# A change to a kernel

A Trainium2 kernel in raw Bass. Each change is traced through the code before it is run; then its result is given, and at the end why.

## The inputs

From the reference program:

~~~python
kernel_name = 'mk_vit_tower_d1_tok_img256_r4_ec7b78'
~~~

The reference program's inputs, by name, type and shape:

~~~text
x: float32 [16, 1, 128, 512]
L0_tok_W: float32 [64, 64]
L0_tok_b: float32 [64]
L0_tok_pos_embed: float32 [1, 1024, 64]
L0_attn_edge_index: int32 [2, 16384]
L0_attn_edge_attr: float32 [16384, 3]
L0_attn_Wq: float32 [64, 64]
L0_attn_bq: float32 [64]
L0_attn_Wk: float32 [64, 64]
L0_attn_bk: float32 [64]
L0_attn_Wv: float32 [64, 64]
L0_attn_bv: float32 [64]
L0_attn_Wo: float32 [64, 64]
L0_attn_bo: float32 [64]
L0_attn_We: float32 [3, 8]
L0_attn_be: float32 [8]
L0_ffn_router_w: float32 [8, 64]
L0_ffn_w1: float32 [8, 64, 64]
L0_ffn_b1: float32 [8, 64]
L0_ffn_w2: float32 [8, 64, 64]
L0_ffn_b2: float32 [8, 64]
~~~

## The kernel

This version passes the check below. Parts that the changes do not touch are left out, as marked.

~~~python
import concourse.bass as bass
from concourse import mybir
from contextlib import ExitStack
F32 = mybir.dt.float32
BF16 = mybir.dt.bfloat16
I32 = mybir.dt.int32
ALU = mybir.AluOpType
ACT = mybir.ActivationFunctionType
AX = mybir.AxisListType
P = 128
NB = 16
T = 1024
D = 64
H = 8
HD = D // H
NCH = T // P
E = 16384
EC = E // P
NX = 8
EPS = 1e-5
POWER_BITS = 255 << 23
BANK = 512
# ... lines 23 to 27 left out
HALF_ROWS = 64
BIAS_ROW = PART_ROWS
SHIFT_ROW = PART_ROWS + PARTS
SCORE_ROWS = SHIFT_ROW + PARTS
QUADS = 2 * 2 * NCH
SIDE_QUADS = (15,)
SIDES = len(SIDE_QUADS)
EXPS = [(q, half) for q in range(QUADS) for half in range(2) if not (half and q in SIDE_QUADS)]
EXP_OF = {place: k for k, place in enumerate(EXPS)}
BLOCKS = len(EXPS)
HALF_BLOCKS = EXP_OF[QUADS // 2, 0]
# ... lines 39 to 41 left out
PROB_BUFS = 8
EVAC_SLOTS = {8 * g + 7 + LAG: g for g in range(3)}
LAST_EVAC_SLOT = LAG - 1
AUX_SLOTS = {0: ("side_0", 0), 1: ("side_1", 0), 2: ("qk0", 0), 4: ("qk0", 1), 5: ("out_proj", 0), 7: ("out_proj",
# ... lines 46 to 52 stand in the diff
POST = ["out_proj", "router", "combine_t"]
FIRST_STEPS = ["embed_0", "embed_1", "norm_t_0", "qk0", "qk1", "v", "sq", "norm_t_1"]
FIRST_DRAINS = ["embed_0", "embed_1", "qk0", "qk1", "v", "sq", "norm_t_1"]
CENTRE_SLOT, SCALE_SLOT, SPLIT_SLOT, SHIFT_SLOT, LEAD_SLOT, NORM_SLOT = 8, 10, 14, 20, 24, 25
ROUTER_EXP_BLOCK = 39
PAIRS = NX // 2
# ... lines 59 to 64 stand in the diff
SPREAD_UNIT, CENTRE_UNIT, SCALE_UNIT, ADD_UNIT = 6, 7, 8, 9
ROUTER_UNIT = 21
# ... lines 67 to 79 left out
LOG2E, LOWEST_POWER = 1.4426950408889634, -126.0
ROUNDER = 1.5 * 2.0 ** 23 + 127.0
POWER_TERMS = (1.0000000716547632, -0.6931469670642797, 0.24022119723443014, -0.055507132741090856,
# ... lines 83 to 88 left out
    if slot not in AUX_SLOTS:
# ... lines 90 to 100 left out
def aux_count(b, step):
    return aux_before(b) + aux_order(b).index(step) + 1
# ... lines 103 to 108 left out
def attention(nc, pool, io, psum, scratch, out):
    H_all, ident, ident_bf = (pool[k] for k in ("H_all", "ident", "ident_bf"))
    q_parts_d, k_parts_d, fb_d = (scratch[k] for k in ("q_parts", "k_parts", "fb"))
    x2_d, cT_d, h2_d, xn_d = (scratch[k] for k in ("x2", "cT", "h2", "xn"))
    comb_d = scratch["comb"]
    ctx = ExitStack()
    with ctx:
        def sb(name, shape, dt):
            return ctx.enter_context(nc.sbuf_tensor(name, shape, dt))
        def sem(name):
            return ctx.enter_context(nc.semaphore(name))
# ... lines 120 to 155 left out
        w1 = sb("w1", [P, PAIRS, P], F32)
# ... lines 157 to 161 left out
        b2_rows = sb("b2_rows", [P, 2, D], BF16)
        spread = sb("spread", [P, PAIRS, P], BF16)
# ... lines 164 to 196 left out
        rq_turned = sb("rq_turned", [32, 32], F32)
        rq_top = sb("rq_top", [1, 1], F32)
# ... lines 199 to 205 stand in the diff
        oT = sb("oT", [P, BANK // 32, 32], F32)
        o_inv = sb("o_inv", [P, BANK // 32], F32)
# ... lines 208 to 212 left out
        def exps_through(b, q):
            return exp_at(b, q, 0 if q in SIDE_QUADS else 1) + 1
        def values_before(n):
            return QUADS * (n // BLOCKS) + EXPS[n % BLOCKS][0] + 1
        o_acc = psum[:, 6 * BANK:7 * BANK]
        aux = psum[:, 7 * BANK:8 * BANK]
# ... lines 219 to 236 left out
        aux_filled = sem("aux_filled")
        aux_drained = sem("aux_drained")
# ... lines 239 to 260 left out
        pv_done = sem("pv_done")
# ... lines 262 to 280 left out
        prep_chain = sem("prep_chain")
# ... lines 282 to 290 stand in the diff
        fb_chain = sem("fb_chain")
# ... lines 292 to 299 left out
        SIDE_CHAIN = 8
# ... lines 301 to 304 left out
        def by_half(rows):
            return rows.rearrange("p (t c) d -> p t c d", t=2)
        def by_chunk(bank):
            return bank.rearrange("p (c t e) -> p t c e", t=2, e=D)
        def alone(eng):
            eng.sem_inc(stood_alone, 1)
# ... lines 311 to 313 left out
        def sync_steps(sp):
            def load_x(bp):
                sp.dma_start(xT[:, :], io["xT"][bp, :, :]).then_inc(x_loaded, 16)
            def store_parts(eng, bp, hgs, stored):
                eng.wait_ge(parts_ready, bp + 1)
                for hg in hgs:
                    q_rows = slice(hg * 32, hg * 32 + 32)
                    k_rows = slice(D + hg * 32, D + hg * 32 + 32)
                    slot = 0
# ... lines 323 to 343 left out
            def load_x2(bq):
                sp.wait_ge(x2_stored, 16 * QUARTERS * (bq + 1))
                if bq:
                    sp.wait_ge(aux_filled, aux_count(bq, "router"))
                sp.dma_start(x2T[:, :], x2_d[bq]).then_inc(x2_loaded, 16)
# ... lines 349 to 360 left out
            def load_normal(n):
                sp.wait_ge(xn_stored, 16 * QUARTERS * (n - 1))
                if n == 2:
                    sp.wait_ge(first_filled, FIRST_STEPS.index("v") + 1)
                else:
                    sp.wait_ge(aux_filled, aux_count(n - 3, "v"))
                sp.dma_start(xnT[:, n % 2, :], xn_d[n]).then_inc(xn_loaded, 16)
            def store_combine(bq):
                sp.dma_start(cT_d[bq, :, :], cT[:, :]).then_inc(cT_stored, 16)
# ... lines 370 to 372 left out
            def load_rows(hg):
                pairs = slice(2 * hg, 2 * hg + 2)
                for par in range(2):
                    r = slice(HALF_ROWS * par, HALF_ROWS * par + PART_ROWS)
                    for dst, src in ((QA, q_parts_d[hg]), (KA, k_parts_d[hg])):
                        rows = src.rearrange("a (d h t) i -> t (a d) h i", h=2, t=2)
                        sp.dma_start(dst[r, pairs, :], rows[par]).then_inc(aug_loaded[hg], 16)
# ... lines 380 to 394 left out
        def pool_steps(g):
            def prep_rstd(bp):
                g.wait_ge(var_ready, bp + 1)
                g.tensor_tensor(rstd[:, :], ve[:, :], neg_half[:, :], ALU.pow).then_inc(rstd_ready, 1)
            def prep_rq(bp):
                g.wait_ge(rq2_ready, bp + 1)
                g.tensor_tensor(rq[0:H, 0:1], rq2[:, :], half[:, :], ALU.pow).then_inc(rq_ready, 1)
            def copy_v(hg):
                hs = slice(4 * hg, 4 * hg + 4)
                src = v_new[:, :, 32 * hg:32 * hg + 32].rearrange("p c (h d) -> p c h d", d=HD)
                g.tensor_copy(VA[:, :, hs, 0:HD], src).then_inc(va_ready, 1)
            def add_bo(b):
                g.wait_ge(xn_made, b + 1)
# ... lines 408 to 438 stand in the diff
                def link(ins):
                    count[0] += 1
                    ins.then_inc(sem, 1)
                    v.wait_ge(sem, base + count[0])
# ... lines 443 to 445 left out
            def measure(src, stats_, link):
# ... lines 447 to 449 left out
                alone(v)
            def spread_of(stats_, mv_, ve_, link, ready):
# ... lines 452 to 454 left out
                v.tensor_scalar(ve_[:, :], mv_[:, :, 1], EPS, None, ALU.add).then_inc(ready, 1)
# ... lines 456 to 471 left out
            def lead_step(step, n, filled, st, bank=aux, full=aux_filled, free=aux_drained, freed=None):
                freed = freed or filled
                v.wait_ge(full, filled)
                if step == "embed":
                    st["lead"] = chain(lead_chain, LEAD_CHAIN * n, LEAD_CHAIN)
                    v.tensor_tensor(by_half(H_all[:, ds(n * NCH, NCH), :]), by_chunk(bank), by_half(posb[:, :, :]),
                                    ALU.add).then_inc(free, 1)
# ... lines 479 to 483 left out
            def normalise(n):
                scales = rstd[:, :].rearrange("p (t c) -> p t c", t=2).unsqueeze(3).broadcast_to([P, 2, NCH // 2, D])
                v.wait_ge(rstd_ready, n + 1)
                v.tensor_tensor(xn[:, :, :, :].rearrange("p c t d -> p t c d"), by_half(centred[:, :, :]), scales,
                                ALU.mult).then_inc(xn_made, 1)
# ... lines 489 to 501 left out
            def prep_step(step, bp, filled, st, bank=aux, full=aux_filled, free=aux_drained, freed=None):
# ... lines 503 to 508 left out
                if step in ("qk0", "qk1"):
                    n = int(step[-1])
                    v.tensor_scalar(qk[:, n * BANK:(n + 1) * BANK], bank, b_qk[:, 0:1], scale_qk[:, 0:1],
                                    ALU.add, ALU.mult).then_inc(free, 1)
                if step == "v":
                    if later(bp):
                        v.wait_ge(va_ready, 2 * bp)
                    v.tensor_tensor(by_half(v_new[:, :, :]), by_chunk(bank),
                                    b_v[:, :].unsqueeze(1).unsqueeze(1).broadcast_to([P, 2, NCH // 2, D]),
                                    ALU.add).then_inc(free, 1)
                elif step == "qk1":
                    v.wait_ge(free, freed)
                    split_high(bp, link)
                elif step == "sq":
                    v.reduce_max(sq_max[:, :], bank, AX.X).then_inc(free, 1)
                    v.wait_ge(free, freed)
                    alone(v)
                    square_bounds(link)
            def side_step(step, b, filled):
# ... lines 528 to 548 stand in the diff
                    for hg in range(2):
                        v.wait_ge(aug_loaded[hg], 16 * AUG_DMAS * bp)
                    alone(v)
                v.tensor_scalar(shift_row[:, :], minus_ones[:, :], rq[0:H, 0:1], -RQ_CLIP, ALU.mult,
                                ALU.max).then_inc(shift_ready, 1)
            def flag_of(bp, st):
# ... lines 555 to 560 left out
            def split_high(bp, link):
# ... lines 562 to 566 left out
                v.tensor_tensor(squares[:, :], qk_parts[:, 0, :], qk_parts[:, 0, :],
                                ALU.mult).then_inc(squares_ready, 1)
                link(v.tensor_tensor(qk_rest[:, :], qk[:, :], qk_parts[:, 0, :], ALU.subtract))
            def split_low(link):
                link(v.tensor_copy(qk_parts[:, 1, :], qk_rest[:, :]))
                v.tensor_tensor(qk_parts[:, 2, :], qk_rest[:, :], qk_parts[:, 1, :],
                                ALU.subtract).then_inc(parts_ready, 1)
            def square_bounds(link):
# ... lines 575 to 577 left out
                v.tensor_tensor(q_sq_max[:, :], sq_max[0:H, :], sq_moved[:, 0:1], ALU.max)
                link(v.tensor_tensor(k_sq_max[:, :], sq_moved[:, 1:2], sq_moved[:, 2:3], ALU.max))
# ... lines 580 to 586 stand in the diff
            def h1_rows(c):
                return h1[:, :, :] if c is None else h1[:, c, :]
            def measure_tokens(chunks, st):
                for c in chunks:
                    last = v.bn_stats(p_stats[:, c, :], h1_rows(c))
                if NCH - 1 in chunks:
                    st["plink"](last)
                    alone(v)
# ... lines 595 to 598 left out
            def scale_tokens(bq):
                v.wait_ge(p_rstd_ready, bq + 1)
                for t in range(2):
                    last = v.tensor_tensor(x2[:, t, :, :, :].rearrange("p h c k -> p c h k"),
                                           by_half(p_centred[:, :, :])[:, t].rearrange("p c (h k) -> p c h k", h=2),
                                           p_rstd[:, :].rearrange("p (t c) -> p t c", t=2)[:, t].unsqueeze(2).unsqueeze(3)
                                           .broadcast_to([P, NCH // 2, 2, 32]), ALU.mult)
# ... lines 606 to 622 left out
            def post_step(step, bq, filled, st):
# ... lines 624 to 628 left out
                if step == "out_proj":
                    v.wait_ge(bo_added, bq + 1)
                    v.tensor_tensor(by_half(h1[:, :, :]), by_chunk(aux), by_half(hq), ALU.add).then_inc(aux_drained, 1)
                    v.wait_ge(aux_drained, filled)
                elif step == "router":
                    v.transpose(logits_by[:, :], aux[:, 0:P]).then_inc(aux_drained, 1)
                    v.wait_ge(aux_drained, filled)
# ... lines 636 to 640 left out
                    v.tensor_tensor(logits[:, :, :].rearrange("p (c t) e -> p c t e", t=2), raw,
                                    by_t.unsqueeze(3).broadcast_to([P, NCH // 2, 2, NX]),
                                    ALU.subtract).then_inc(logits_ready, 1)
                else:
                    if later(bq):
                        v.wait_ge(cT_stored, 16 * bq)
                    v.tensor_copy(in_columns(cT[:, :]), in_tokens(aux.bitcast(BF16)[:, 0:BANK])).then_inc(aux_drained, 1)
# ... lines 648 to 703 left out
        def tensor_steps(pe):
            def aux_step(step, n, drained, part=None, aux=aux, filled=aux_filled):
                halves = (0, 1) if part is None else (part,)
                chunks = [c for c in range(NCH // 2) if c // 2 in halves]
                if drained and 0 in halves:
                    pe.wait_ge(aux_drained, drained)
# ... lines 710 to 720 left out
                elif step in ("qk0", "qk1"):
                    rows = slice(D * int(step[-1]), D * int(step[-1]) + D)
                    if step == "qk0" and n >= 2:
                        pe.wait_ge(xn_loaded, 16 * (n - 1))
                    for i in halves:
                        cols = slice(i * BANK // 2, (i + 1) * BANK // 2)
# ... lines 727 to 740 left out
                elif step in SIDE:
# ... lines 742 to 744 left out
                    rows = slice(HALF_ROWS * (h % 2), HALF_ROWS * (h % 2) + SCORE_ROWS)
# ... lines 746 to 767 left out
        with ExitStack() as edge_ctx:
# ... lines 769 to 780 left out
            base = esb("base", [P, EC // 4], I32)
# ... lines 782 to 834 left out
            with nc.Block() as block:
                @block.sync
                def _(sp):
                    load_x, _, first_parts, _, _, _, _, _, _, _, load_rows, load_zeros, _ = sync_steps(sp)
# ... lines 839 to 845 left out
                    sp.wait_ge(first_filled, FIRST_STEPS.index("embed_0") + 1)
# ... lines 847 to 857 left out
                    sp.wait_ge(first_filled, FIRST_STEPS.index("embed_1") + 1)
# ... lines 859 to 864 left out
                def _(act):
                    for t in range(2):
                        rows = slice(t * D, (t + 1) * D)
                        for a, src in enumerate((io["Wq"], io["Wk"])):
                            act.dma_start(w_qk[rows, a, :], src).then_inc(w_loaded, 16)
# ... lines 870 to 893 left out
                    act.wait_ge(first_filled, FIRST_STEPS.index("norm_t_0") + 1)
                    nc.scalar.activation(in_columns(xnT[:, 0, :]), in_tokens(first_bank["norm_t_0"]), ACT.Copy).then_inc(first_turned, 1)
# ... lines 896 to 902 stand in the diff
                    g.iota(exp_bits[:, :], pattern=[[0, 1]], base=1, channel_multiplier=2).then_inc(iotas, 1)
                    for n in range(4):
                        g.wait_ge(iotas, 2 + n)
                        g.iota(base[32 * n:32 * n + 32, :], pattern=[[4, EC // 4]], base=n + 1, channel_multiplier=0
# ... lines 907 to 910 left out
                    g.affine_select(out=ident[:, :], in_=ident[:, :], compare_op=ALU.not_equal, fill=1.0, base=0,
# ... lines 912 to 916 left out
                    prep_rstd(0)
# ... lines 918 to 923 left out
                    prep_rq(0)
                    prep_rstd(1)
# ... lines 926 to 928 left out
                    g.wait_ge(first_drained, FIRST_DRAINS.index("v") + 1)
                    for hg in range(2):
# ... lines 931 to 937 stand in the diff
                    st = {}
                    def place_of(name):
                        return dict(bank=first_bank[name], full=first_filled, free=first_drained,
                                    freed=FIRST_DRAINS.index(name) + 1)
                    def lead_first(step, n):
                        name = f"{step}_{n}"
                        lead_step(step, n, FIRST_STEPS.index(name) + 1, st, **place_of(name))
                    def prep_first(step):
                        prep_step(step, 0, FIRST_STEPS.index(step) + 1, st, **place_of(step))
# ... lines 947 to 977 left out
                    v.tensor_tensor(posb[:, :, :], posb[:, :, :], tok_b[:, :].unsqueeze(1).broadcast_to([P, NCH, D]),
                                    ALU.add).then_inc(const_ready, 1)
# ... lines 980 to 1004 left out
                    v.tensor_scalar(idx[:, :], winp[:, :], -1.0, 0.0, ALU.add, ALU.max).then_inc(idx_ready, 1)
# ... lines 1006 to 1054 left out
                    v.tensor_tensor(bparts[:, 2, :], b_rest[:, :], bparts[:, 1, :],
                                    ALU.subtract).then_inc(bparts_ready, 1)
# ... lines 1057 to 1059 left out
                def _(pe):
# ... lines 1061 to 1081 left out
                    pe.wait_ge(first_drained, FIRST_DRAINS.index("embed_0") + 1)
                    first_step("v", 0)
                    pe.wait_ge(const_ready, 4)
                    pe.wait_ge(first_drained, FIRST_DRAINS.index("qk1") + 1)
# ... lines 1086 to 1096 left out
        first_gelu = sb("first_gelu", [P, 1], F32)
        fb_max = sb("fb_max", [P, FB_UNITS], F32)
# ... lines 1099 to 1106 stand in the diff
        act_h = probs[:, 0:H_BUFS, :]
        gated = probs[:, H_BUFS:2 * H_BUFS, :]
        hid = [psum[:, 2 * BANK * i:2 * BANK * (i + 1)] for i in range(2)]
        wgt = psum[:, 4 * BANK:6 * BANK]
# ... lines 1111 to 1117 stand in the diff
        gelued = sem("m_gelued")
        gated_ready = sem("m_gated")
        summed = sem("m_summed")
# ... lines 1121 to 1125 left out
        TOKEN_LOADS = 16 * 2
        END = aux_before(NB)
        with nc.Block() as block:
            @block.sync
            def _(sp):
# ... lines 1131 to 1133 left out
                def body(b):
# ... lines 1135 to 1148 left out
                    if b:
                        sp.wait_ge(aux_drained, aux_count(b, "combine_t"))
# ... lines 1151 to 1160 left out
                    if b + 3 < NB:
                        sp.wait_ge(aux_filled, aux_count(b, "embed"))
                        load_x(b + 3)
# ... lines 1164 to 1175 stand in the diff
                        sp.wait_ge(comb_stored, 16 * COMB_STORES * (b + 1))
                    if u >= 2 * WEIGHT_BUFS:
# ... lines 1178 to 1189 left out
                def store_half(n):
                    sp.wait_ge(y_taken, NB + n)
                    cols = slice(n * BANK // 2, (n + 1) * BANK // 2)
                    sp.dma_start(out[NB - 1, :, cols], result[:, (NB - 1) % 2, cols]).then_inc(stored[(NB - 1) % 2], 16)
                first_parts(sp, 1)
                load_rows(1)
                for dst, src in ((w2[:, :, :], io["w2"]), (b1[:, :], io["b1"]),
                                 (w1[0:D, :, :].rearrange("k m n -> k (m n)"), io["w1"]),
                                 (w1[D:P, :, :].rearrange("k m n -> k (m n)"), io["w1"])):
# ... lines 1199 to 1206 stand in the diff
                            load_weights(2 * i + 1)
                    body(b)
                for u in range(UNITS):
# ... lines 1210 to 1214 left out
                    if POST_UNITS.get(u - 1) == "combine_t":
                        sp.wait_ge(aux_drained, END + POST.index("combine_t") + 1)
                        store_combine(NB - 1)
# ... lines 1218 to 1225 stand in the diff
                            if b + 2 < NB:
# ... lines 1227 to 1232 left out
                for i in range(2):
# ... lines 1234 to 1240 stand in the diff
                def expert_constants():
                    g.dma_start(b2[:, :], io["b2"]).then_inc(b2_loaded, 16)
                    g.memset(b2_rows[:, :, :], 0.0).then_inc(b2_room, 1)
                    g.memset(spread[:, :, :], 0.0).then_inc(spread_ready, 1)
                    view = spread[:, :, :].rearrange("k m (e n) -> k m e n", e=2)
                    for n in range(2 * PARTS):
                        g.wait_ge(spread_ready, n + 1)
                        row = D * (n // PARTS) + NX * (n % PARTS)
                        g.affine_select(out=view, in_=view, compare_op=ALU.not_equal, fill=1.0, base=-row,
                                        pattern=[[-2, PAIRS], [-1, 2], [0, D]], channel_multiplier=1
# ... lines 1251 to 1254 left out
                    g.tensor_tensor(b2_rest[:, :], b2[:, :], b2_parts[:, 0, :], ALU.subtract).then_inc(b2_split, 1)
# ... lines 1256 to 1258 left out
                    g.tensor_tensor(b2_parts[:, 2, :], b2_rest[:, :], b2_parts[:, 1, :], ALU.subtract).then_inc(b2_split, 1)
                    g.wait_ge(b2_split, 4)
                    g.wait_ge(b2_room, 1)
                    for t in range(2):
                        for part, (lo, hi) in enumerate(COMB_COPIES):
# ... lines 1264 to 1280 stand in the diff
                        prep_rq(b + 1)
                    if b + 2 < NB:
                        prep_rstd(b + 2)
                    if b + 1 < NB:
                        g.wait_ge(aux_drained, aux_count(b, "v"))
# ... lines 1286 to 1291 stand in the diff
                g.wait_ge(b2_placed, 16 * 2 * PARTS)
            @block.scalar
            def _(act):
                def exp_block(n):
                    act.wait_ge(scored, n + 1)
                    if n >= PROB_BUFS:
                        act.wait_ge(pv_done, values_before(n - PROB_BUFS))
# ... lines 1299 to 1324 left out
                def gelu(u):
                    act.wait_ge(hidden, u + 1)
                    if u >= H_BUFS:
                        act.wait_ge(gated_ready, u - H_BUFS + 1)
                    nc.scalar.activation(act_h[:, u % H_BUFS, :], hid[u % 2], ACT.Gelu,
                                         bias=b1[:, u % PAIRS:u % PAIRS + 1]).then_inc(gelued, 1)
                def move(b):
                    act.wait_ge(summed, PAIRS * (b + 1))
                    if b >= Y_BUFS:
                        act.wait_ge(y_taken, b - Y_BUFS + 1)
                    nc.scalar.activation(yT[:, b % Y_BUFS, :], ysum, ACT.Copy).then_inc(yT_moved, 1)
# ... lines 1336 to 1338 left out
                act.wait_ge(pv_done, QUADS * NB - H_BUFS // 2)
                for u in range(UNITS):
                    gelu(u)
                    if u % PAIRS == 3 and u > PAIRS:
                        move(u // PAIRS - 1)
                    if u == ROUTER_UNIT:
# ... lines 1345 to 1351 stand in the diff
                measure_tokens, spread_tokens, centre_tokens, scale_tokens, turn_x2, add_tokens, turn_tokens = tokens_steps
                share_experts, compare_above, compare_equal, break_ties, add_ties, rank_experts = rank_steps
                choose_experts, weigh_experts, part_weights, turn_weights = weigh_steps
                def evacuate(b, g, turn=True):
                    hg, ih = g // 2, g % 2
                    link, close = chain(evac_chain, EVAC_CHAIN * b + EVAC_BASE[g], EVAC_BASE[g + 1] - EVAC_BASE[g])
                    if later(b) or g:
                        v.wait_ge(on_ready, GROUPS * b + g)
                    v.wait_ge(pv_done, QUADS * b + 8 * g + 8)
                    v.transpose(oT[:, :, :].rearrange("p j r -> p (j r)"), o_acc).then_inc(o_evacuated, 1)
                    v.wait_ge(o_evacuated, GROUPS * b + g + 1)
                    alone(v)
# ... lines 1364 to 1380 left out
                def fallback(b, hg, flag):
                    base = 2 * b + hg
                    with v.If(flag != 0):
                        for u in range(FB_UNITS):
                            v.wait_ge(fb_scored, FB_SCORED * base + u + 1)
                            v.tensor_reduce(fb_max[:, u:u + 1], score_buf(u % 2), AX.X, ALU.max,
                                            negate=True).then_inc(fb_maxed, 1)
                        v.wait_ge(fb_scored, FB_SCORED * base + FB_UNITS + 1)
                        v.tensor_copy(fb_rows[:, :], psum[0:FB_UNITS, 4 * BANK:4 * BANK + P]).then_inc(fb_chain, 1)
                        v.wait_ge(fb_chain, FB_CHAIN * base + 1)
                        v.tensor_copy(fb_parts[:, 0, :], fb_rows[:, :]).then_inc(fb_chain, 1)
                        v.wait_ge(fb_chain, FB_CHAIN * base + 2)
                        v.tensor_tensor(fb_rest[:, :], fb_rows[:, :], fb_parts[:, 0, :],
                                        ALU.subtract).then_inc(fb_chain, 1)
                        v.wait_ge(fb_chain, FB_CHAIN * base + 3)
                        v.tensor_copy(fb_parts[:, 1, :], fb_rest[:, :]).then_inc(fb_chain, 1)
                        v.wait_ge(fb_chain, FB_CHAIN * base + 4)
                        v.tensor_tensor(fb_parts[:, 2, :], fb_rest[:, :], fb_parts[:, 1, :],
                                        ALU.subtract).then_inc(fb_maxed, 1)
# ... lines 1400 to 1402 left out
                def body(b):
# ... lines 1404 to 1406 left out
                    for slot in range(QUADS):
# ... lines 1408 to 1419 left out
                        if slot == SHIFT_SLOT and b + 1 < NB:
                            shift_of(b + 1, st)
                            flag_of(b + 1, st)
                        if slot == LEAD_SLOT and b + 2 < NB:
                            lead_centre(b + 2, st)
                        if slot == NORM_SLOT and b + 2 < NB:
                            turn_normal(b + 2)
                        found = step_of(b, slot)
                        if found and is_last(found[0], found[1]):
                            step, _, image = found
                            if step in LEAD:
                                lead_step(step, image, aux_count(b, step), st)
                            elif step in SIDE:
                                side_step(step, image, aux_count(b, step))
                            elif step in PREP:
                                prep_step(step, image, aux_count(b, step), st)
                            else:
                                post_step(step, image, aux_count(b, step), st)
                            if step == "out_proj":
# ... lines 1439 to 1448 stand in the diff
                        if slot == COMBINE_SLOT and b:
                            share_experts(b - 1, st)
# ... lines 1451 to 1455 left out
                        if slot == WEIGH_SLOT and b:
# ... lines 1457 to 1460 left out
                def gate(u):
# ... lines 1462 to 1464 left out
                    else:
                        v.wait_ge(weights, u // 2 + 1)
                    if u >= H_BUFS:
                        v.wait_ge(summed, u - H_BUFS + 1)
                    v.tensor_tensor(gated[:, u % H_BUFS, :], act_h[:, u % H_BUFS, :],
                                    wgt_rows[u // 2 % WEIGHT_BUFS] if u % 2 else wgt, ALU.mult).then_inc(gated_ready, 1)
                def take(b):
# ... lines 1472 to 1475 left out
                    v.tensor_tensor(result[:, b % 2, :], yT[:, b % Y_BUFS, :], m_h2[:, b % 2, :],
                                    ALU.add).then_inc(y_taken, 1)
                def take_half(n):
# ... lines 1479 to 1483 left out
                    cols = slice(n * BANK // 2, (n + 1) * BANK // 2)
                    v.tensor_tensor(result[:, b % 2, cols], last_ysum[n][:, cols], m_h2[:, b % 2, cols],
                                    ALU.add).then_inc(y_taken, 1)
# ... lines 1487 to 1489 left out
                v.wait_ge(pv_done, QUADS * NB)
# ... lines 1491 to 1538 left out
            def _(pe):
# ... lines 1540 to 1558 left out
                def values(b, q):
# ... lines 1560 to 1564 left out
                    if q in SIDE_QUADS:
                        pe.wait_ge(side_done, SIDES * b + SIDE_QUADS.index(q) + 1)
                    for g in range(4):
                        h, ih, jt = head_of(q, g)
                        cols = slice((g % 2) * BANK, (g % 2 + 1) * BANK)
                        aside = g >= 2 and q in SIDE_QUADS
                        weights = side_n[:, cols] if aside else probs[:, exp_at(b, q, g // 2) % PROB_BUFS, cols]
                        last = pe.matmul(o_acc[32 * g:32 * g + 32, :], VA[:, jt, h, :], weights,
                                         start=(jt == 0), stop=(jt == NCH - 1))
                    last.then_inc(pv_done, 1)
                def fallback(b, hg, flag):
                    base = 2 * b + hg
                    with pe.If(flag != 0):
                        if later(b) or hg:
                            pe.wait_ge(exped, BLOCKS * b + HALF_BLOCKS * hg)
                        for u in range(FB_UNITS):
                            if u >= 2:
                                pe.wait_ge(fb_maxed, FB_MAXED * base + u - 1)
# ... lines 1583 to 1589 left out
                        pe.wait_ge(fb_maxed, FB_MAXED * base + FB_UNITS)
# ... lines 1591 to 1594 left out
                    pe.wait_ge(fb_moved, FB_MOVED * (base + 1))
                def body(b):
                    pe.wait_ge(flag_ready, b + 1)
                    flag = pe.value_load(flags[0:1, ds(b, 1)], min_val=0, max_val=1)
                    for q in range(QUADS):
# ... lines 1600 to 1604 left out
                        if found:
                            step, part, image = found
                            aux_step(step, image, aux_count(b, step) - 1, part if step in HALVED else None)
                        if q >= LAG:
                            values(b, q - LAG)
                        elif b:
                            values(b - 1, QUADS + q - LAG)
# ... lines 1612 to 1623 stand in the diff
                    b, m = u // PAIRS, u % PAIRS
                    if u:
# ... lines 1626 to 1632 stand in the diff
                    b, m = u // PAIRS, u % PAIRS
                    pe.wait_ge(gated_ready, u + 1)
                    if m == 0 and b:
# ... lines 1636 to 1642 stand in the diff
                                         gated[:, u % H_BUFS, t * BANK:(t + 1) * BANK], start=False, stop=(m == PAIRS - 1))
                    last.then_inc(summed, 1)
                pe.wait_ge(bparts_moved, 96)
                all_batches(pe, body)
                def sum_last(n, us):
                    b = NB - 1
                    cols = slice(n * BANK // 2, (n + 1) * BANK // 2)
                    for u in us:
                        m = u % PAIRS
                        pe.wait_ge(gated_ready, u + 1)
                        if m == 0 and n == 0:
                            pe.wait_ge(yT_moved, b)
# ... lines 1655 to 1661 stand in the diff
                                             gated[:, u % H_BUFS, rest], start=False, stop=(m == PAIRS - 1))
                    if us[-1] == UNITS - 1:
                        last.then_inc(half_summed, 1)
                pe.wait_ge(experts_loaded, 16 * EXPERT_LOADS)
                values(NB - 1, QUADS - 2)
                hidden_rows(0)
                values(NB - 1, QUADS - 1)
# ... lines 1669 to 1672 left out
                for u in range(0, UNITS - 2, 2):
# ... lines 1674 to 1676 left out
                    if u in POST_UNITS:
                        n = END + POST.index(POST_UNITS[u])
# ... lines 1679 to 1691 left out
def vit_tower(nc, xT, tok_WT, tok_b, pos, tgt, edge_attr, Wq, bq, Wk, bk, Wv, bv, Wo, bo, We, be, router_wT,
# ... lines 1693 to 1703 left out
    with ExitStack() as ctx:
        def sb(name, shape, dt):
            return ctx.enter_context(nc.sbuf_tensor(name, shape, dt))
        psum = ctx.enter_context(nc.psum_tensor("psum", [P, 8 * BANK], F32))
# ... lines 1708 to 1710 left out
def kernel(x, L0_tok_W, L0_tok_b, L0_tok_pos_embed, L0_attn_edge_index, L0_attn_edge_attr, L0_attn_Wq, L0_attn_bq,
# ... lines 1712 to 1722 left out
    side = HD
# ... lines 1724 to 1726 left out
    w1 = np.asarray(L0_ffn_w1)
    arrays = dict(
# ... lines 1729 to 1734 left out
        w1=laid(w1.transpose(1, 0, 2).reshape(D, NX * D)),
# ... lines 1736 to 1746 left out
~~~

## The check

Each version is built for the chip and then run in the instruction-level simulator with its race detector on. The run must end, and the outputs must be finite and agree with the reference within bounds. A version can fail by a data race, a semaphore race, a deadlock, NaN or inf, wrong values, a read of memory that it has not written, or a refusal by the build. The simulator fills memory that was never written with NaN and refuses most reads of bytes that still belong to an earlier tile. The race detector takes semaphore waits and drains, with what follows from them, as order. Queue order serves between TensorE's matmuls and transposes, except in the row-tile case below; on another engine it does not order a compute instruction's write after an earlier compute instruction's read, whatever the distance. It also counts as data races, when nothing orders them, two engines on one PSUM bank and 32-partition quadrant, reads included; two matmuls from different row tiles of one tiling mode into one bank and quadrant; and two Pool instructions in which different Q7 cores both read or both write the same 16 partitions, the cores being counted from each operand's start partition. A wait on an engine's compute instruction covers its earlier compute instructions. Most reads of SBUF or PSUM bytes last written under another tensor's name are refused, padding included.

## Change 1, to the kernel above

~~~diff
--- before.py
+++ after.py
@@ -46,7 +46,7 @@
              1), 10: ("qk1", 0), 12: ("qk1", 1), 16: ("sq", 0), 18: ("router", 0), 21: ("embed", 0), 23:
              ("embed", 1), 26: ("v", 0), 28: ("v", 1), 30: ("combine_t", 0)}
 SIDE = ["side_0", "side_1"]
-FRACTION_SLOTS, POWER_SLOTS = (3,), (15,)
+PASS_SLOTS = {2: (0,), 3: (1,), 4: (2,), 5: (3,), 6: (4,), 8: (5,), 10: (6,), 11: (7,), 13: (8,)}
 HALVED = ["qk0", "qk1", "out_proj", "v", "embed"]
 LEAD = ["embed", "norm_t"]
 PREP = ["qk0", "qk1", "v", "sq"]
@@ -59,6 +59,7 @@
 UNITS = PAIRS * NB
 COMB_SLOTS = 8
 WEIGHT_BUFS = 4
+TOKEN_BUFS = 4
 COMB_COPIES = ((0, 24), (24, 48), (48, 64))
 POST_UNITS = {2: "out_proj", 16: "router", 32: "combine_t"}
 STATS_UNITS = {4: range(NCH // 2), 5: range(NCH // 2, NCH)}
@@ -199,7 +200,7 @@
         shift_row = sb("shift_row", [H, T], BF16)
         flags = sb("flags", [1, NB], I32)
         VA = sb("VA", [P, NCH, H, 32], F32)
-        side_y = sb("side_y", [P, 2, 2 * BANK], F32)
+        side_y = sb("side_y", [P, 2 * BANK], F32)
         side_n = sb("side_n", [P, 2 * BANK], F32)
         side_f = sb("side_f", [P, 2 * BANK], F32)
         side_p = sb("side_p", [P, 2 * BANK], F32)
@@ -282,9 +283,6 @@
         post_chain = sem("post_chain")
         evac_chain = sem("evac_chain")
         side_chain = sem("side_chain")
-        side_rounded = sem("side_rounded")
-        side_split = sem("side_split")
-        side_ready = sem("side_ready")
         side_done = sem("side_done")
         fb_scored = sem("fb_scored")
         fb_maxed = sem("fb_maxed")
@@ -408,31 +406,7 @@
                 rows = H_all[:, ds(b * NCH, NCH), :]
                 g.tensor_tensor(rows, rows, b_o[:, :].unsqueeze(1).broadcast_to([P, NCH, D]),
                                 ALU.add).then_inc(bo_added, 1)
-            def side_round(b, side):
-                n = SIDES * b + side
-                g.wait_ge(aux_drained, aux_count(b, SIDE[2 * side + 1]))
-                if n:
-                    g.wait_ge(pv_done, QUADS * ((n - 1) // SIDES) + SIDE_QUADS[(n - 1) % SIDES] + 1)
-                    alone(g)
-                g.tensor_scalar(side_n[:, :], side_y[:, n % 2, :], ROUNDER, None, ALU.add).then_inc(side_rounded, 1)
-            def side_terms(b, side, first, last):
-                n = SIDES * b + side
-                base = SIDE_CHAIN * n
-                for c in range(first, last - 1, -1):
-                    if c == 4:
-                        g.wait_ge(side_split, n + 1)
-                        g.tensor_scalar(side_p[:, :], side_f[:, :], POWER_TERMS[5], POWER_TERMS[4], ALU.mult,
-                                        ALU.add).then_inc(side_chain, 1)
-                    else:
-                        g.tensor_scalar(side_p[:, :], side_p[:, :], POWER_TERMS[c], None, ALU.add).then_inc(side_chain, 1)
-                    g.wait_ge(side_chain, base + 2 * (4 - c) + 1)
-                    g.tensor_tensor(side_p[:, :], side_p[:, :], side_f[:, :], ALU.mult).then_inc(side_chain, 1)
-                    g.wait_ge(side_chain, base + 2 * (4 - c) + 2)
-            def side_power(b, side):
-                n = SIDES * b + side
-                g.tensor_scalar(side_y[:, n % 2, :].bitcast(I32), side_n[:, :], 1.5 * 2.0 ** 23, 2.0 ** 23, ALU.subtract,
-                                ALU.mult).then_inc(side_ready, 1)
-            return prep_rstd, prep_rq, copy_v, add_bo, side_round, side_terms, side_power
+            return prep_rstd, prep_rq, copy_v, add_bo
         def vector_steps(v):
             def chain(sem, base, total):
                 count = [0]
@@ -528,21 +502,33 @@
                 i = SIDE.index(step)
                 n = SIDES * b + i // 2
                 v.wait_ge(aux_filled, filled)
-                if n >= 2 and i % 2 == 0:
-                    v.wait_ge(side_done, n - 1)
+                if n and i % 2 == 0:
+                    v.wait_ge(side_done, n)
                     alone(v)
-                v.tensor_scalar(side_y[:, n % 2, i % 2 * BANK:(i % 2 + 1) * BANK], aux, LOG2E, LOWEST_POWER, ALU.mult,
+                v.tensor_scalar(side_y[:, i % 2 * BANK:(i % 2 + 1) * BANK], aux, LOG2E, LOWEST_POWER, ALU.mult,
                                 ALU.max).then_inc(aux_drained, 1)
-            def side_fraction(b, side):
-                n = SIDES * b + side
-                v.wait_ge(side_rounded, n + 1)
-                v.scalar_tensor_tensor(side_f[:, :], side_n[:, :], ROUNDER, side_y[:, n % 2, :], ALU.subtract,
-                                       ALU.subtract).then_inc(side_split, 1)
-            def side_product(b, side):
-                n = SIDES * b + side
-                v.wait_ge(side_ready, n + 1)
-                v.scalar_tensor_tensor(side_n[:, :], side_p[:, :], POWER_TERMS[0], side_y[:, n % 2, :], ALU.add,
-                                       ALU.mult).then_inc(side_done, 1)
+            def side_pass(b, n):
+                base = SIDE_CHAIN * b
+                y = side_y[:, :]
+                if n:
+                    v.wait_ge(side_chain, base + n)
+                elif b:
+                    v.wait_ge(pv_done, QUADS * (b - 1) + SIDE_QUADS[0] + 1)
+                if n == 0:
+                    last = v.tensor_scalar(side_n[:, :], y, 1.0, ROUNDER, ALU.mult, ALU.add)
+                elif n == 1:
+                    last = v.scalar_tensor_tensor(side_f[:, :], side_n[:, :], ROUNDER, y, ALU.subtract, ALU.subtract)
+                elif n == 2:
+                    last = v.tensor_scalar(side_p[:, :], side_f[:, :], POWER_TERMS[5], POWER_TERMS[4], ALU.mult, ALU.add)
+                elif n == 3:
+                    last = v.tensor_tensor(side_p[:, :], side_p[:, :], side_f[:, :], ALU.mult)
+                elif n < 7:
+                    last = v.scalar_tensor_tensor(side_p[:, :], side_p[:, :], POWER_TERMS[7 - n], side_f[:, :], ALU.add, ALU.mult)
+                elif n == 7:
+                    last = v.tensor_scalar(y.bitcast(I32), side_n[:, :].bitcast(I32), 23, None, ALU.logical_shift_left)
+                else:
+                    last = v.scalar_tensor_tensor(side_n[:, :], side_p[:, :], POWER_TERMS[0], y, ALU.add, ALU.mult)
+                last.then_inc(side_chain if n < SIDE_CHAIN else side_done, 1)
             def shift_of(bp, st):
                 v.wait_ge(rq_ready, bp + 1)
                 if later(bp):
@@ -580,7 +566,7 @@
                 v.tensor_tensor(rq2[:, :], q_sq_max[:, :], k_sq_max[:, :], ALU.mult).then_inc(rq2_ready, 1)
             lead = (lead_step, lead_centre, normalise, turn_normal)
             first = (spread_of, lead_subtract, split_low, subtract_mean)
-            shift = (shift_of, flag_of, side_step, side_fraction, side_product)
+            shift = (shift_of, flag_of, side_step, side_pass)
             return chain, measure, centre, lead, prep_step, shift, first
         def vector_post(v):
             chain, _, _, _, _, _, (spread_of, _, _, subtract_mean) = vector_steps(v)
@@ -896,7 +882,7 @@
                     place_bias(act, 1)
                 @block.gpsimd
                 def _(g):
-                    prep_rstd, prep_rq, copy_v, add_bo, _, _, _ = pool_steps(g)
+                    prep_rstd, prep_rq, copy_v, add_bo = pool_steps(g)
                     g.iota(digits32[:, :, :], pattern=[[1, 32], [0, 2]], base=0, channel_multiplier=0,
                            allow_small_or_imprecise_dtypes=True).then_inc(iotas, 1)
                     g.wait_ge(iotas, 1)
@@ -931,7 +917,7 @@
                         copy_v(hg)
                 @block.vector
                 def _(v):
-                    chain, _, _, lead, prep_step, (shift_of, flag_of, _, _, _), first = vector_steps(v)
+                    chain, _, _, lead, prep_step, (shift_of, flag_of, _, _), first = vector_steps(v)
                     lead_step, lead_centre, normalise, _ = lead
                     spread_of, lead_subtract, split_low, _ = first
                     link, close = chain(e_chain, 0, EDGE_CHAIN)
@@ -1099,8 +1085,8 @@
         fb_rows = sb("fb_rows", [FB_UNITS, P], F32)
         fb_rest = sb("fb_rest", [FB_UNITS, P], F32)
         fb_parts = sb("fb_parts", [FB_UNITS, PARTS, P], BF16)
-        m_x2 = sb("m_x2", [P, 2, BANK], F32)
-        m_cT = sb("m_cT", [P, 2, BANK], BF16)
+        m_x2 = sb("m_x2", [P, TOKEN_BUFS, BANK], F32)
+        m_cT = sb("m_cT", [P, TOKEN_BUFS, BANK], BF16)
         m_h2 = sb("m_h2", [P, 2, BANK], F32)
         yT = sb("yT", [P, Y_BUFS, BANK], F32)
         result = sb("result", [P, 2, BANK], F32)
@@ -1111,7 +1097,7 @@
         wgt_rows = [H_all[:, 2 * NCH * i:2 * NCH * (i + 1), :].rearrange("p c d -> p (c d)") for i in range(WEIGHT_BUFS)]
         ysum = o_acc
         last_ysum = [ysum, psum[:, 0:BANK]]
-        tokens = [sem(f"m_tokens_{i}") for i in range(2)]
+        tokens = [sem(f"m_tokens_{i}") for i in range(TOKEN_BUFS)]
         rows_spread = [sem(f"m_rows_spread_{i}") for i in range(WEIGHT_BUFS)]
         hidden = sem("m_hidden")
         weights = sem("m_weights")
@@ -1164,12 +1150,13 @@
                 def load_tokens(b):
                     sp.wait_ge(x2_stored, 16 * QUARTERS * (b + 1))
                     sp.wait_ge(cT_stored, 16 * (b + 1))
-                    if b >= 2:
-                        sp.wait_ge(hidden, PAIRS * (b - 1))
-                        sp.wait_ge(weights, PAIRS // 2 * (b - 1))
-                        sp.wait_ge(summed, PAIRS * (b - 2) + 1)
-                    sp.dma_start(m_x2[:, b % 2, :], x2_d[b, :, :]).then_inc(tokens[b % 2], 16)
-                    sp.dma_start(m_cT[:, b % 2, :], cT_d[b, :, :]).then_inc(tokens[b % 2], 16)
+                    if b >= TOKEN_BUFS:
+                        old = b - TOKEN_BUFS
+                        sp.wait_ge(hidden, PAIRS * (old + 1))
+                        sp.wait_ge(weights, PAIRS // 2 * (old + 1))
+                        sp.wait_ge(summed, PAIRS * old + 1)
+                    sp.dma_start(m_x2[:, b % TOKEN_BUFS, :], x2_d[b, :, :]).then_inc(tokens[b % TOKEN_BUFS], 16)
+                    sp.dma_start(m_cT[:, b % TOKEN_BUFS, :], cT_d[b, :, :]).then_inc(tokens[b % TOKEN_BUFS], 16)
                 def load_weights(u):
                     b, m, i = u // PAIRS, u % PAIRS, u // 2 % WEIGHT_BUFS
                     if m == 1:
@@ -1199,8 +1186,8 @@
                     sp.dma_start(dst, src).then_inc(experts_loaded, 16)
                 for b in range(NB):
                     if b == NB - 1:
-                        load_tokens(0)
-                        load_tokens(1)
+                        for n in range(TOKEN_BUFS):
+                            load_tokens(n)
                         load_residual(0)
                         load_residual(1)
                         for i in range(WEIGHT_BUFS):
@@ -1218,8 +1205,8 @@
                         store_weights(NB - 1)
                     if u == G_UNIT + 1:
                         store_tokens(NB - 1)
-                    if u % PAIRS == 3 and u // PAIRS + 2 < NB:
-                        load_tokens(u // PAIRS + 2)
+                    if u % PAIRS == 3 and u // PAIRS + TOKEN_BUFS < NB:
+                        load_tokens(u // PAIRS + TOKEN_BUFS)
                     for b in range(NB - 1):
                         if token_unit(b) + 1 == u:
                             store(b)
@@ -1234,7 +1221,7 @@
                     sp.wait_ge(stored[i], 8 * NB + (16 if i == (NB - 1) % 2 else 0))
             @block.gpsimd
             def _(g):
-                prep_rstd, prep_rq, copy_v, add_bo, side_round, side_terms, side_power = pool_steps(g)
+                prep_rstd, prep_rq, copy_v, add_bo = pool_steps(g)
                 def post_pow(bq):
                     g.wait_ge(p_var_ready, bq + 1)
                     g.tensor_tensor(p_rstd[:, :], p_ve[:, :], neg_half[:, :], ALU.pow).then_inc(p_rstd_ready, 1)
@@ -1264,17 +1251,9 @@
                             rows = slice(D * t + lo, D * t + hi)
                             g.dma_start(b2_rows[rows, t, :], b2_parts[rows, part, :]).then_inc(b2_placed, 16)
                 def body(b):
-                    side_round(b, 0)
-                    if b:
-                        g.wait_ge(pv_done, QUADS * b)
-                        alone(g)
-                        copy_v(1)
                     add_bo(b)
-                    side_terms(b, 0, 4, 3)
                     if b:
                         post_pow(b - 1)
-                    side_terms(b, 0, 2, 1)
-                    side_power(b, 0)
                     if b == 0:
                         expert_constants()
                     if b + 1 < NB:
@@ -1286,6 +1265,10 @@
                         g.wait_ge(pv_done, QUADS * b + 16)
                         alone(g)
                         copy_v(0)
+                    if b + 1 < NB:
+                        g.wait_ge(pv_done, QUADS * b + 32)
+                        alone(g)
+                        copy_v(1)
                 g.wait_ge(w_out_loaded, 16 * OUT_LOADS)
                 all_batches(g, body)
                 post_pow(NB - 1)
@@ -1345,7 +1328,7 @@
                         router_exp(NB - 1)
             @block.vector
             def _(v):
-                chain, _, _, lead, prep_step, (shift_of, flag_of, side_step, side_fraction, side_product), rest = vector_steps(v)
+                chain, _, _, lead, prep_step, (shift_of, flag_of, side_step, side_pass), rest = vector_steps(v)
                 lead_step, lead_centre, _, turn_normal = lead
                 split_low = rest[2]
                 post_step, tokens_steps, rank_steps, weigh_steps = vector_post(v)
@@ -1439,10 +1422,9 @@
                                 measure_tokens(range(NCH), st)
                         if slot == LAST_EVAC_SLOT and b:
                             evacuate(b - 1, 3)
-                        if slot in FRACTION_SLOTS:
-                            side_fraction(b, FRACTION_SLOTS.index(slot))
-                        if slot in POWER_SLOTS:
-                            side_product(b, POWER_SLOTS.index(slot))
+                        if slot in PASS_SLOTS:
+                            for n in PASS_SLOTS[slot]:
+                                side_pass(b, n)
                         if slot == CENTRE_SLOT and b:
                             spread_tokens(st)
                             centre_tokens(st)
@@ -1612,12 +1594,12 @@
                 def hidden_rows(u):
                     b, m = u // PAIRS, u % PAIRS
                     if m == 0:
-                        pe.wait_ge(tokens[b % 2], TOKEN_LOADS * (b // 2 + 1))
+                        pe.wait_ge(tokens[b % TOKEN_BUFS], TOKEN_LOADS * (b // TOKEN_BUFS + 1))
                     if u >= 2:
                         pe.wait_ge(gelued, u - 1)
                     for t in range(2):
                         rows = slice(D * t, D * (t + 1))
-                        last = pe.matmul(hid[u % 2][:, t * BANK:(t + 1) * BANK], w1[rows, m, :], m_x2[rows, b % 2, :],
+                        last = pe.matmul(hid[u % 2][:, t * BANK:(t + 1) * BANK], w1[rows, m, :], m_x2[rows, b % TOKEN_BUFS, :],
                                          start=True, stop=True)
                     last.then_inc(hidden, 1)
                 def weight_rows(u):
@@ -1626,7 +1608,7 @@
                         pe.wait_ge(gated_ready, u - 1)
                     for t in range(2):
                         rows = slice(D * t, D * (t + 1))
-                        last = pe.matmul(wgt[:, t * BANK:(t + 1) * BANK], spread[rows, m, :], m_cT[rows, b % 2, :],
+                        last = pe.matmul(wgt[:, t * BANK:(t + 1) * BANK], spread[rows, m, :], m_cT[rows, b % TOKEN_BUFS, :],
                                          start=True, stop=True)
                     last.then_inc(weights, 1)
                 def sum_experts(u):
@@ -1636,7 +1618,7 @@
                         pe.wait_ge(yT_moved, b)
                     if m == 0:
                         for t in range(2):
-                            pe.matmul(ysum[D * t:D * (t + 1), :], b2_rows[:, t, :], m_cT[:, b % 2, :],
+                            pe.matmul(ysum[D * t:D * (t + 1), :], b2_rows[:, t, :], m_cT[:, b % TOKEN_BUFS, :],
                                       start=True, stop=False)
                     for t in range(2):
                         last = pe.matmul(ysum[D * t:D * (t + 1), :], w2[:, m, :],
@@ -1655,7 +1637,7 @@
                         if m == 0:
                             for t in range(2):
                                 pe.matmul(last_ysum[n][D * t:D * (t + 1), cols], b2_rows[:, t, :],
-                                          m_cT[:, b % 2, cols], start=True, stop=False)
+                                          m_cT[:, b % TOKEN_BUFS, cols], start=True, stop=False)
                         for t in range(2):
                             rest = slice(t * BANK + cols.start, t * BANK + cols.stop)
                             last = pe.matmul(last_ysum[n][D * t:D * (t + 1), cols], w2[:, m, :],
~~~

### Trace

1. Hunks in order.
- `PASS_SLOTS` replaces the fraction/power slots: nine passes at slots 2,3,4,5,6,8,10,11,13.
- `TOKEN_BUFS = 4`.
- `side_y` shrinks from two slots to one.
- Semaphores `side_rounded`, `side_split`, `side_ready` go.
- Pool's `side_round`, `side_terms`, `side_power` go.
- `side_step` writes the single `side_y`; `side_pass` runs the power chain on Vector with `side_chain` and `side_done`.
- Tuple unpackings follow.
- `m_x2`, `m_cT`, `tokens` go to four, with `load_tokens`, its callers, and the indices in `hidden_rows`, `weight_rows`, `sum_experts`, `sum_last`.
- Pool's body: `copy_v(1)` moves from the start of the next body to the end of this one.

2. Unpackings. `pool_steps` returns four and both callers take four. `shift` has four entries, matched by `(shift_of, flag_of, _, _)` and by `(shift_of, flag_of, side_step, side_pass)`. No printed line uses a removed name.

3. Chain counts. Passes 0 to 7 increment `side_chain`, eight per image, and `SIDE_CHAIN = 8`. Image 0: pass 1 waits 1, pass 8 waits 8. Image 1: base 8, pass 1 waits 9. Image 15: base 120, pass 8 waits 128. Pass 8 increments `side_done`, once per image. `values(b, 15)` waits `SIDES * b + 1`, which is b+1. The counts agree.

4. Arithmetic. Pass 0 gives y*1+ROUNDER. Pass 1 gives f = (n - ROUNDER) - y. Pass 2 gives T5*f+T4, pass 3 multiplies by f, passes 4, 5, 6 add T3, T2, T1 and multiply by f, and pass 8 adds T0 and multiplies by the power. This is the removed Horner chain. Pass 7 shifts the bits of n left by 23. ROUNDER holds 1.5*2^23+127, so the low bits are 127+k. Bit 22 and above leave the word and (127+k)<<23 remains. With y at least -126, k is at least -126 and the exponent field at least 1. The skill's page on DVE scalar operands gives exact raw-bit logical shifts, with the immediate as a raw pattern. How the builder encodes the integer 23 is not printed, but it is passed as an integer with both sides bitcast to I32. No value fault is visible.

5. Overwrites inside the chain. Pass 7 writes `side_y` after passes 0 and 1 read it, and its wait for base+7 covers both. Pass 8 writes `side_n`, read by pass 7, behind base+8. Across images, pass 0 of image b writes `side_n`, which PE read in `values(b-1, 15)`. The wait `pv_done >= QUADS*(b-1)+16` covers that: 16 for b=1, 464 for b=15. `side_step` for b writes `side_y` after pass 8 of b-1 read it; `v.wait_ge(side_done, n)` with n=b covers that. `side_f` and `side_p` are rewritten behind waits that cover the previous image.

6. What orders pass 0's read of `side_y`? The writers are the two `side_step` calls at slots 0 and 1, each `.then_inc(aux_drained, 1)`. The removed Pool reader had `g.wait_ge(aux_drained, aux_count(b, SIDE[2 * side + 1]))`, and that wait left with its block. The new reader is `v.tensor_scalar(side_n[:, :], y, 1.0, ROUNDER, ...)`. Its only wait comes from `if n: ... elif b:`. With n=0 and b=0 neither branch runs. With b=1 it waits for `pv_done` 16, which PE reached in the previous image, so it says nothing about side_1's write of this image.

7. Do neighbours close it for b=0?
- Slot 1: `side_1` waits `aux_filled` and writes `side_y[:, 512:1024]`. Its `alone(v)` needs `i % 2 == 0` and n nonzero, so it does not run. The `aux_filled` wait precedes the write.
- Slot 2: `AUX_SLOTS` gives ("qk0", 0), the first half of a halved step, so `is_last` should not admit Vector work. `LAST_EVAC_SLOT and b` is off for b=0. The printed slot conditions 8, 10, 14, 20, 24, 25 are not 2. Pass 0 follows.
- Lines 1408 to 1419 are left out; a wait hidden there is neither assumed nor excluded.

So side_1's write and pass 0's read are neighbouring Vector instructions over the same bytes with no printed wait between them.

8. Does Vector's queue serve as order? The skill's VectorE page says the DRAIN does not make a same-engine read-after-write safe: without a semaphore, the tail of the tile just written is read stale. It also says one intervening DVE op removed that effect in the measurement, but none is printed here between side_1 and pass 0. The surrounding code places a wait for each such pair: `v.wait_ge(aux_drained, filled)` after the out_proj addition, and `o_evacuated` after the transpose in `evacuate`. The pair is unordered for the detector.

9. Later images. `evacuate(b - 1, 3)` runs at slot LAG-1, before the passes of that slot. If LAG-1 were 2, its `o_evacuated` wait would cover side_1 for b of 1 and more. LAG is in a left-out line. Image 0 gains nothing from it.

10. Pool's moved copy. Before, `copy_v(1)` in body b waited `QUADS*b`. Now body b-1 waits `QUADS*(b-1)+32`, the same number, with `b + 1 < NB` keeping 15 copies. `v` was already awaited through `aux_drained` in that body. For a cycle: out_proj of image b-1 in body b needs `bo_added >= b`, given by `add_bo(b-1)` before this point. PE reaches `pv_done` 32b during body b's first slots, fed by the scalar exps and the previous image's values. No printed cycle appears.

11. Token buffers. Four loads at b = 15 fill slots 0 to 3, each semaphore getting 32. Image 4 waits old=0: `hidden` 4, `weights` 2, `summed` 1. Its load is issued at u=3 and PE waits for 32*(4//4+1) = 64. Image 15 loads at u=47, slot 3, old=11: `hidden` 48, `weights` 24, `summed` 45, and PE waits 32*4 = 128. `store_combine(NB-1)` is at u=33 on the same queue, before that load. Each slot's two DMAs share a semaphore, but only the full total is awaited. The last reader of `m_cT`'s old slot is the bias matmul at m=0, covered by `summed` 4*old+1. These hold.

12. Space. Per partition, `m_x2` adds 4 KiB, `m_cT` 2 KiB, and `side_y` gives back 4 KiB, a net 2 KiB. The total cannot be formed from the printed lines.

13. Weighing. The chain, the token ring and Pool's copy close. The unordered read of `side_y` by pass 0 in image 0 stands on every schedule, since no printed wait covers side_1's completion, and it comes first in time. Stale values would be a consequence of the same gap, but the detector should report it first. The forecast is a data race on `side_y`; the remaining doubt is a wait in the left-out lines or a detector lenient on same-engine reads after writes.

Verdict before the run: it fails with a data race (chance of passing: 14 in 100).

### Result

The version failed with a data race.

~~~text
RaceCondition: Single-core race (core 0)
READ(side_y) without proper synchronization with prior op WRITE(side_y) which is DVE instruction #131, but this READ is only synchronized with DVE instructions through #130.
Prior Instruction I-6042 : DVE TensorScalarPtr wait:S[aux_filled]>=2 out=[dt.float32@side_y_set+512:[[1024, 128], [1, 512]]] in=[dt.float32@psum_set+3584:[[4096, 128], [1, 512]], 1.4426950408889634, -126] op0=AluOpType.mult reverse0=False op1=AluOpType.max reverse1=False apply_transpose=False is_tensor_scalar_addr=False is_scalar_tensor_tensor=False is_tensor_tensor_scan=False negate_second_output=False  update:S[aux_drained]++1
Current Instruction I-6043 : DVE TensorScalarPtr out=[dt.float32@side_n_set:[[1024, 128], [1, 1024]]] in=[dt.float32@side_y_set:[[1024, 128], [1, 1024]], 1, 12583039] op0=AluOpType.mult reverse0=False op1=AluOpType.add reverse1=False apply_transpose=False is_tensor_scalar_addr=False is_scalar_tensor_tensor=False is_tensor_tensor_scan=False negate_second_output=False  update:S[side_chain]++1
~~~

## Trying a fix

Steps 6 to 8 found this fault: I-6042 is image 0's side_1 write, DVE #131 at offset 512, and I-6043 is pass 0's read, ordered only through #130. Pass 0 needs the lost aux_drained wait, in every image, beside its pv_done wait; alone(v) follows side_step's form with two waits.

~~~diff
--- before.py
+++ after.py
@@ -513,6 +513,9 @@
                 if n:
                     v.wait_ge(side_chain, base + n)
-                elif b:
-                    v.wait_ge(pv_done, QUADS * (b - 1) + SIDE_QUADS[0] + 1)
+                else:
+                    v.wait_ge(aux_drained, aux_count(b, SIDE[1]))
+                    if b:
+                        v.wait_ge(pv_done, QUADS * (b - 1) + SIDE_QUADS[0] + 1)
+                        alone(v)
                 if n == 0:
                     last = v.tensor_scalar(side_n[:, :], y, 1.0, ROUNDER, ALU.mult, ALU.add)
~~~

The wait names side_1's own increment, 2 in image 0, so both halves of side_y are complete before pass 0. That increment is issued earlier on Vector, at slot 1, so no cycle arises. Passes 1 to 8 already chain, and space is unchanged. What remains is what the early stop hid: pass 7's integer immediate, Pool's later copy_v(1) and the four token buffers. Their printed counts agree, so a pass is likely. Chance of passing: 84 in 100.

The patched version passed the check.

The pass confirms the `aux_drained` wait in a simulator run; the patched version was not run on a chip. The patch cures the fault and gives up only the overlap of pass 0 with side_1's write, which the data forbids. `v.wait_ge(aux_drained, filled)` at the end of `side_step` for side_1 would serve too. The added `alone(v)` was not tested apart from the wait, so its need is not proven. Nor is it shown that every image needs the `aux_drained` wait: the message reports image 0 alone, and whether a wait in `evacuate` already covers the later images depends on `LAG`, which is in a left-out line.

## Why change 1 failed

The rule comes from the message: a Vector read needs more than queue order after a Vector write. Before the change the removed `side_round` held the wait for this edge, `g.wait_ge(aux_drained, aux_count(b, SIDE[2 * side + 1]))`, and it left with the Pool block.

On a chip: the skill's VectorE page says the DRAIN does not make a same-engine read-after-write safe, and measured the tail of a just-written tile read stale by the next op. The write and this read end on the same bytes, but the measured case was a copy of the tail alone, while this read starts at the first element of `side_y` and comes to the tail much later. So the measurement does not show that this pair reads stale values, and nothing printed guarantees that it does not; this pair was not run on a chip.

The trace in hindsight. The forecast before the run was right. Steps 6 and 7 decided it: the lost wait, then side_1 and pass 0 as neighbours in image 0. The message settles the doubt of step 7 about left-out lines for image 0, and that of step 13 about the detector.

Step 9 rested on the unseen LAG and claimed nothing firm. Steps 3, 4, 5, 10 and 11 covered much of what the early stop could have hidden, in part over left-out lines; the patched version's pass agrees with them in the simulator.

To carry over. When a consumer moves from another engine onto the producer's own queue, check that the wait deleted with the old consumer is carried over or that another wait gives the same order, and trace the first iteration, where branches such as `if n` and `elif b` may leave no wait at all.
